# A change to a kernel

A Trainium2 kernel in Tile for eight cores. Each change is traced through the code before it is run; then its result is given, and at the end why.

## The inputs

From the reference program:

~~~python
kernel_name = 'mk_seq_postln_d1_jaxref_r8_8682ca'
_drawn_inputs = setup_float32
def setup_float32(seed: int=0):
    np.random.seed(seed)
    _w = jnp.asarray
    def _L0_attn_setup():
        import jax, jax.numpy as jnp
        import numpy as np
        import math
        B, T, E = (1, 256, 128)
        H = 16
        D = E // H
        L = 64
        key = jax.random.key(0)
        ks = jax.random.split(key, 7)
        s = lambda fan: 1.0 / math.sqrt(fan)
        return {'hidden_states': jax.random.normal(ks[0], (B, T, E), dtype=jnp.float32), 'Wq': jax.random.normal(ks[1], (E, E), dtype=jnp.float32) * s(E), 'Wk_down': jax.random.normal(ks[2], (L, E), dtype=jnp.float32) * s(E), 'Wv_down': jax.random.normal(ks[3], (L, E), dtype=jnp.float32) * s(E), 'q_to_latent': jax.random.normal(ks[4], (H, D, L), dtype=jnp.float32) * s(D), 'v_up': jax.random.normal(ks[5], (H, L, D), dtype=jnp.float32) * s(L), 'Wout': jax.random.normal(ks[6], (E, E), dtype=jnp.float32) * s(E)}
    _L0_attn_in = _L0_attn_setup()
    def _L0_ffn_setup():
        import jax, jax.numpy as jnp
        import numpy as np
        B, S, D = (4, 256, 128)
        E, H, TOP_K = (8, 256, 2)
        key = jax.random.key(0)
        k_x, k_g, k_w1, k_w2, k_w3 = jax.random.split(key, 5)
        s_d = 1.0 / np.sqrt(D)
        s_h = 1.0 / np.sqrt(H)
        return {'x': jax.random.normal(k_x, (B, S, D), dtype=jnp.float32), 'w_gate': jax.random.normal(k_g, (D, E), dtype=jnp.float32) * s_d, 'w1': jax.random.normal(k_w1, (E, D, H), dtype=jnp.float32) * s_d, 'w3': jax.random.normal(k_w3, (E, D, H), dtype=jnp.float32) * s_d, 'w2': jax.random.normal(k_w2, (E, H, D), dtype=jnp.float32) * s_h}
    _L0_ffn_in = _L0_ffn_setup()
    _d = {'L0_attn_hidden_states': _L0_attn_in['hidden_states'], 'L0_attn_Wq': _L0_attn_in['Wq'], 'L0_attn_Wk_down': _L0_attn_in['Wk_down'], 'L0_attn_Wv_down': _L0_attn_in['Wv_down'], 'L0_attn_q_to_latent': _L0_attn_in['q_to_latent'], 'L0_attn_v_up': _L0_attn_in['v_up'], 'L0_attn_Wout': _L0_attn_in['Wout'], 'L0_ffn_w_gate': _L0_ffn_in['w_gate'], 'L0_ffn_w1': _L0_ffn_in['w1'], 'L0_ffn_w3': _L0_ffn_in['w3'], 'L0_ffn_w2': _L0_ffn_in['w2']}
    _x0 = _d['L0_attn_hidden_states']
    _d['L0_attn_hidden_states'] = jax.random.normal(jax.random.fold_in(jax.random.key(0), 1), (16, 512, 128), dtype=_x0.dtype)
    del _x0
    return _d
def setup_float32(seed=0):
    import zlib
    import numpy as np
    out = dict(_drawn_inputs(seed))
    spreads = {}
    factors = {}
    for name, (base, spread) in spreads.items():
        noise = np.random.default_rng([zlib.crc32(name.encode()), seed]).standard_normal(out[name].shape)
        drawn = base * np.exp(spread * noise) if base else spread * noise
        out[name] = jnp.asarray(drawn.astype(out[name].dtype))
    for name, factor in factors.items():
        out[name] = (out[name] * factor).astype(out[name].dtype)
    return out
def setup_inputs():
    return {k: jnp.asarray(v).astype(jnp.bfloat16) for k, v in setup_float32(0).items()}
~~~

## The kernel

This version passes the check below.

~~~python
import concourse.bass as bass
import concourse.tile as tile
from concourse import mybir
BF = mybir.dt.bfloat16
F32 = mybir.dt.float32
ACT = mybir.ActivationFunctionType
ALU = mybir.AluOpType
GROUPS = [list(range(8))]
NB = 2
T = 512
H = 16
NE = 8
def input_shard_spec():
    return {"L0_attn_hidden_states": (("core_a", "core_b", "hbm"), None, None)}
def kernel(tc, ins, outs):
    nc = tc.nc
    hs = ins["L0_attn_hidden_states"]
    out = outs[0]
    with (
        tc.sbuf_pool(name="const", bufs=1) as cp,
        tc.sbuf_pool(name="work", bufs=3) as wp,
        tc.psum_pool(name="acc", bufs=1) as ap,
    ):
        warm = cp.tile([128, 512], BF, name="warm")
        nc.vector.memset(warm[:], 0.0)
        wact = cp.tile([128, 1], F32, name="wact")
        nc.scalar.activation(wact[:], warm[:, 0:1], ACT.Exp)
        identb = cp.tile([128, 128], BF, name="identb")
        nc.gpsimd.memset(identb[:], 1.0)
        nc.gpsimd.affine_select(identb[:], identb[:], pattern=[[-1, 128]], compare_op=ALU.is_equal, fill=0.0, base=0, channel_multiplier=1)
        q2l = cp.tile([128, 64], BF, name="q2l")
        nc.sync.dma_start(out=q2l[:], in_=ins["L0_attn_q_to_latent"].rearrange("h d l -> (h d) l"))
        x = [cp.tile([128, 4, 128], BF, name=f"x{b}") for b in range(NB)]
        nc.sync.dma_start(out=x[0][:].rearrange("p (f j) e -> p f j e", f=2), in_=hs[0].rearrange("(f p j) e -> p f j e", f=2, j=2))
        wkd = cp.tile([64, 128], BF, name="wkd")
        nc.sync.dma_start(out=wkd[:], in_=ins["L0_attn_Wk_down"][:, :])
        wq = cp.tile([128, 128], BF, name="wq")
        nc.sync.dma_start(out=wq[:], in_=ins["L0_attn_Wq"][:, :])
        wvd = cp.tile([64, 128], BF, name="wvd")
        nc.sync.dma_start(out=wvd[:], in_=ins["L0_attn_Wv_down"][:, :])
        vup = cp.tile([64, 16, 8], BF, name="vup")
        nc.sync.dma_start(out=vup[:], in_=ins["L0_attn_v_up"].rearrange("h l d -> l h d"))
        nc.sync.dma_start(out=x[1][:].rearrange("p (f j) e -> p f j e", f=2), in_=hs[1].rearrange("(f p j) e -> p f j e", f=2, j=2))
        wout = cp.tile([128, 128], BF, name="wout")
        nc.sync.dma_start(out=wout[:], in_=ins["L0_attn_Wout"][:, :])
        wgb = cp.tile([128, 8], BF, name="wgb")
        nc.sync.dma_start(out=wgb[:], in_=ins["L0_ffn_w_gate"][:, :])
        w1 = cp.tile([128, NE, 256], BF, name="w1")
        nc.sync.dma_start(out=w1[:], in_=ins["L0_ffn_w1"].rearrange("e d h -> d e h"))
        w3 = cp.tile([128, NE, 256], BF, name="w3")
        nc.sync.dma_start(out=w3[:], in_=ins["L0_ffn_w3"].rearrange("e d h -> d e h"))
        w2 = cp.tile([128, NE, 2, 128], BF, name="w2")
        nc.sync.dma_start(out=w2[:], in_=ins["L0_ffn_w2"].rearrange("e (c p) d -> p e c d", p=128))
        hm = cp.tile([128, 16], F32, name="hm")
        nc.gpsimd.memset(hm[:], 1.0)
        nc.gpsimd.affine_select(hm[:], hm[:], pattern=[[-8, 16]], compare_op=ALU.is_ge, fill=0.0, base=0, channel_multiplier=1)
        nc.gpsimd.affine_select(hm[:], hm[:], pattern=[[8, 16]], compare_op=ALU.is_ge, fill=0.0, base=7, channel_multiplier=-1)
        tri = cp.tile([128, 64], BF, name="tri")
        nc.gpsimd.memset(tri[:], 1.0)
        for o in (0, 64):
            nc.gpsimd.affine_select(tri[o : o + 64, :], tri[o : o + 64, :], pattern=[[1, 64]], compare_op=ALU.is_ge, fill=0.0, base=0, channel_multiplier=-1)
        vd = [cp.tile([128, 8, 8, 18], BF, name=f"vd{b}") for b in range(NB)]
        pz = [cp.tile([128, 2, 2, 2, 64], BF, name=f"pz{i}") for i in range(6)]
        xd = [cp.tile([128, 8, 2, 64], BF, name=f"xd{b}") for b in range(NB)]
        def fill_v(b):
            nc.gpsimd.memset(vd[b][:], 0.0)
            nc.gpsimd.memset(vd[b][0:64, :, :, 8:9], 1.0)
            nc.gpsimd.memset(vd[b][64:128, :, :, 17:18], 1.0)
        for t in pz:
            nc.gpsimd.memset(t[:, :, :, 0, :], 0.0)
        fill_v(0)
        km = [cp.tile([128, 8, 8, 2, 64], BF, name=f"km{b}") for b in range(NB)]
        wvT = cp.tile([128, 128], BF, name="wvT")
        wkT = cp.tile([128, 128], BF, name="wkT")
        wqT = cp.tile([128, 128], BF, name="wqT")
        woutT = cp.tile([128, 128], BF, name="woutT")
        wgh = cp.tile([128, 8], BF, name="wgh")
        wgl = cp.tile([128, 8], BF, name="wgl")
        ncs = cp.tile([128, 8], F32, name="ncs")
        onesq = cp.tile([128, 128], BF, name="onesq")
        q2lT = cp.tile([64, 128], BF, name="q2lT")
        xT = [cp.tile([128, T], BF, name=f"xT{b}") for b in range(NB)]
        qT = [cp.tile([128, T], BF, name=f"qT{b}") for b in range(NB)]
        kT = [cp.tile([128, T], BF, name=f"kT{b}") for b in range(NB)]
        pvt = [cp.tile([128, 4, 128], BF, name=f"pvt{b}") for b in range(NB)]
        x1 = [cp.tile([128, 4, 128], F32, name=f"x1{b}") for b in range(NB)]
        x1T = [cp.tile([128, T], BF, name=f"x1T{b}") for b in range(NB)]
        xg = [cp.tile([128, NE, T], BF, name=f"xg{b}") for b in range(NB)]
        gTs = [[cp.tile([128, 256], BF, name=f"gT{b}{f}") for f in range(2)] for b in range(NB)]
        expbase = cp.tile([128, 2], F32, name="expbase")
        rsall = cp.tile([128, 2, 2, 2, 16], F32, name="rsall")
        okt = cp.tile([128, 128], BF, name="okt")
        okc = cp.tile([128, 1], BF, name="okc")
        oki = cp.tile([1, 1], mybir.dt.int32, name="oki")
        ones = cp.tile([128, 1], BF, name="ones")
        eps = cp.tile([128, 1], F32, name="eps")
        neghalf = cp.tile([128, 2], F32, name="neghalf")
        identf = cp.tile([128, 128], F32, name="identf")
        iota8 = cp.tile([128, 8], F32, name="iota8")
        pools = {}
        def bank(tag="misc"):
            return ap.tile([128, 512], F32, name=tag)
        def big():
            return pools["big"].tile([128, 1024], F32, name="big")
        def tpose(dst, src, copy, ps):
            r, c = src.shape[0], src.shape[1]
            psb = ps[:].bitcast(BF)
            nc.tensor.transpose(psb[0:c, 0:r], src, identb[0:r, 0:r])
            copy(dst, psb[0:c, 0:r])
        def transpose_x(b, ps):
            psb = ps[:].bitcast(BF)
            for n in range(4):
                nc.tensor.transpose(psb[:, n * 128 : (n + 1) * 128], x[b][:, n, :], identb[:])
            return xT[b][:].rearrange("c (f p j) -> c f p j", f=2, j=2), psb[:, 0:512].rearrange("c (f j p) -> c f p j", f=2, j=2)
        def dup_x(b):
            nc.gpsimd.tensor_copy(xd[b][:], xT[b][:].rearrange("p (m s) -> p m s", m=8).unsqueeze(2).to_broadcast([128, 8, 2, 64]))
        def v_mm(b, half, tag):
            ps = bank(tag)
            for m in range(4):
                nc.tensor.matmul(ps[:, m * 128 : (m + 1) * 128], lhsT=xd[b][:, half * 4 + m, :, :].rearrange("p a s -> p (a s)"), rhs=wvT[:], start=True, stop=True)
            return ps[:].rearrange("p (m q a d) -> p m q a d", m=4, q=8, a=2)
        def v_evac(b, half, src):
            m = slice(half * 4, half * 4 + 4)
            nc.vector.tensor_copy(vd[b][0:64, m, :, 0:8], src[0:64, :, :, 0, :])
            nc.vector.tensor_copy(vd[b][64:128, m, :, 9:17], src[64:128, :, :, 1, :])
        def mask_k(b, q):
            for k in range(2):
                nc.vector.tensor_scalar(km[b][:, q, :, k, :], kT[b][:].rearrange("p (m s) -> p m s", m=8), hm[:, 2 * q + k : 2 * q + k + 1], None, op0=ALU.mult)
        def score(dst, b, q, m, t0, t1):
            nc.tensor.matmul(dst, lhsT=km[b][:, q, m, :, :].rearrange("p k s -> p (k s)"), rhs=qT[b][:, t0:t1], start=True, stop=True)
        def mask(dst, src):
            shape = list(src.shape)
            m = tri[:].unsqueeze(1)
            if len(shape) == 4:
                m = m.unsqueeze(1)
            nc.vector.tensor_tensor(dst, src, m.to_broadcast(shape), op=ALU.mult)
        slot = [0]
        normed = set()
        pvq = []
        late = []
        zn = [0]
        class Part:
            def __init__(self, b, f, held=False):
                self.b, self.f, self.acc = b, f, None
                self.held = [] if held else None
            def release(self):
                pvq.extend(self.held)
                self.held = None
            def mm(self, n, q, m, l):
                first = self.acc is None
                if first:
                    self.acc = bank("pv")
                o = self.acc[:, n * 144 + q * 18 : n * 144 + q * 18 + 18]
                nc.tensor.matmul(o, lhsT=l, rhs=vd[self.b][:, m, q, :], start=first, stop=True, skip_group_check=True)
            def normalise(self):
                rs = rsall[:, self.b, self.f, :, :]
                a4 = self.acc[:, 0:288].rearrange("p (n h d) -> p n h d", n=2, h=16)
                nc.vector.reciprocal(rs, a4[:, :, :, 8])
                for n in range(2):
                    nc.vector.tensor_tensor(
                        pvt[self.b][:, 2 * self.f + n, :].rearrange("p (h d) -> p h d", h=16),
                        a4[:, n, :, 0:8],
                        rs[:, n, :].unsqueeze(2).to_broadcast([128, 16, 8]),
                        op=ALU.mult,
                    )
                normed.add((self.b, self.f))
            def zz(self):
                zn[0] += 1
                return pz[zn[0] % 6]
            def pairs01(self, q):
                b, t = self.b, big()
                for i in range(2):
                    score(t[:, i * 256 : i * 256 + 256], b, q + i, 0, 0, 256)
                for i in range(2):
                    o = 512 + i * 256
                    score(t[:, o : o + 192], b, q + i, 1, 64, 256)
                    score(t[:, o + 192 : o + 256], b, q + i, 3, 192, 256)
                a, z = self.expo(t), self.zz()
                def masks():
                    d = a[:, 0:512].rearrange("p (i c s) -> p i c s", i=2, s=64)[:, :, 0, :]
                    mask(d, d)
                    mask(z[:, :, :, 1, :], a[:, 512:1024].rearrange("p (i c s) -> p i c s", i=2, s=64)[:, :, 0:4:3, :])
                l = []
                for i in range(2):
                    o = 512 + i * 256
                    l.append((0, q + i, 0, a[:, i * 256 : i * 256 + 128]))
                    l.append((1, q + i, 0, a[:, i * 256 + 128 : i * 256 + 256]))
                    l.append((0, q + i, 1, self.flat(z, i, 0)))
                    l.append((1, q + i, 1, a[:, o + 64 : o + 192]))
                    l.append((1, q + i, 3, self.flat(z, i, 1)))
                self.after(masks, l)
            def rest0(self):
                self.rest(2, 1, 128)
            def rest1(self):
                self.rest(6, 1, 384)
            def rest(self, m, n, t0):
                b, t = self.b, big()
                for q in range(8):
                    score(t[:, q * 128 : q * 128 + 128], b, q, m, t0, t0 + 128)
                a = self.expo(t)
                def masks():
                    d = a[:].rearrange("p (q c s) -> p q c s", q=8, s=64)[:, :, 0, :]
                    mask(d, d)
                self.after(masks, [(n, q, m, a[:, q * 128 : q * 128 + 128]) for q in range(8)])
            def below1(self, q):
                b, t = self.b, big()
                for m in range(4):
                    score(t[:, m * 256 : m * 256 + 256], b, q, m, 256, 512)
                a = self.expo(t)
                self.after(lambda: None, [(n, q, m, a[:, m * 256 + n * 128 : m * 256 + n * 128 + 128]) for n in range(2) for m in range(4)])
            def pairs1(self, q):
                b, t = self.b, big()
                for i in range(2):
                    o = i * 512
                    score(t[:, o : o + 256], b, q + i, 4, 256, 512)
                    score(t[:, o + 256 : o + 448], b, q + i, 5, 320, 512)
                    score(t[:, o + 448 : o + 512], b, q + i, 7, 448, 512)
                a, z = self.expo(t), self.zz()
                def masks():
                    v = a[:].rearrange("p (i c s) -> p i c s", i=2, s=64)
                    mask(v[:, :, 0, :], v[:, :, 0, :])
                    mask(z[:, :, :, 1, :], v[:, :, 4:8:3, :])
                l = []
                for i in range(2):
                    o = i * 512
                    l.append((0, q + i, 4, a[:, o : o + 128]))
                    l.append((1, q + i, 4, a[:, o + 128 : o + 256]))
                    l.append((0, q + i, 5, self.flat(z, i, 0)))
                    l.append((1, q + i, 5, a[:, o + 320 : o + 448]))
                    l.append((1, q + i, 7, self.flat(z, i, 1)))
                self.after(masks, l)
            def flat(self, z, i, k):
                return z[:, i, k, :, :].rearrange("p a s -> p (a s)")
            def expo(self, t):
                a = wp.tile([128, 1024], BF, name="a", bufs=14)
                last_exp[0] = nc.scalar.activation(a[:], t[:], ACT.Exp, scale=0.125)
                return a
            def after(self, masks, l):
                late.append(masks)
                ready = max(slot[0] + 4, 6)
                for x in l:
                    (pvq if self.held is None else self.held).append((ready, "mm", lambda x=x: self.mm(*x)))
                end_slot()
            def last(self):
                ready = pvq[-1][0]
                pvq.append((ready, "norm", self.normalise))
                pvq.append((ready, "gap", lambda: None))
        def run_pv(k):
            n = 0
            while pvq and n < k and pvq[0][0] <= slot[0]:
                _, kind, f = pvq[0]
                if kind != "mm" and n:
                    return
                pvq.pop(0)
                f()
                n = n + 1 if kind == "mm" else k
        def run_late(keep):
            while len(late) > keep:
                late.pop(0)()
        free = []
        last_exp = [None]
        order = mybir.DependencyInfo(mybir.DependencyClass.NoSync, mybir.DependencyReason.DATA)
        active = []
        waiting = []
        finished = set()
        def step():
            if waiting and waiting[0][0] in normed and all(free or (slot[0] - f) % 2 == 1 or slot[0] - f >= 13 for f, _, _ in active):
                key, g = waiting.pop(0)
                active.append((slot[0], key, g))
            for t in sorted(active, key=lambda t: -((slot[0] - t[0]) % 2)):
                if next(t[2], "end") == "end":
                    active.remove(t)
                    finished.add(t[1])
        def end_slot():
            step()
            run_pv(12)
            f = todo.pop(slot[0], None)
            if f is not None:
                f()
            run_late(3)
            slot[0] += 1
        todo = {}
        def layernorm(src, on_act=False):
            st = wp.tile([128, 2, 6], F32, name="st")
            mv = wp.tile([128, 2, 2], F32, name="mv")
            rstd = wp.tile([128, 2], F32, name="rstd")
            for i in range(2):
                nc.vector.bn_stats(st[:, i, :], src[:, i, :])
            for i in range(2):
                nc.vector.bn_aggr(mv[:, i, :], st[:, i, :])
            if on_act:
                nc.scalar.activation(rstd[:], mv[:, :, 1], ACT.Sqrt, bias=eps[:])
                nc.vector.reciprocal(rstd[:], rstd[:])
            else:
                nc.gpsimd.tensor_scalar(rstd[:], mv[:, :, 1], 1e-5, None, op0=ALU.add)
                nc.gpsimd.tensor_tensor(rstd[:], rstd[:], neghalf[:], op=ALU.pow)
            def scale(dst, eng):
                for i in range(2):
                    last = eng.tensor_scalar(dst[:, i, :], src[:, i, :], mv[:, i, 0:1], rstd[:, i : i + 1], op0=ALU.subtract, op1=ALU.mult)
                return last
            scale.mean = [mv[:, i, 0:1] for i in range(2)]
            scale.rstd = rstd[:]
            return scale
        def check_sums(dst):
            r = rsall[:].rearrange("p b f n h -> p (b f n h)")
            nc.vector.tensor_scalar(okt[:], r, 1e-20, None, op0=ALU.is_ge)
            nc.vector.scalar_tensor_tensor(okt[:], r, 1e20, okt[:], op0=ALU.is_le, op1=ALU.mult)
            nc.vector.tensor_reduce(dst, okt[:], axis=mybir.AxisListType.X, op=ALU.min)
        def post(b, f):
            s2 = slice(2 * f, 2 * f + 2)
            s256 = slice(256 * f, 256 * f + 256)
            psb = bank()[:].bitcast(BF)
            hT = wp.tile([128, 256], BF, name="hT")
            for n in range(2):
                nc.tensor.transpose(psb[:, n * 128 : (n + 1) * 128], pvt[b][:, 2 * f + n, :], identb[:])
            yield
            (nc.scalar.copy if free else nc.vector.tensor_copy)(hT[:], psb[:, 0:256])
            if not free:
                yield
            ps = bank()
            hTj = hT[:].rearrange("c (p j) -> c j p", j=2)
            xTj = xT[b][:, s256].rearrange("c (p j) -> c j p", j=2)
            for j in range(2):
                nc.tensor.matmul(ps[:, j * 128 : (j + 1) * 128], lhsT=hTj[:, j, :], rhs=woutT[:], start=True, stop=True)
            for j in range(2):
                o = ps[:, 256 + 8 * j : 264 + 8 * j]
                nc.tensor.matmul(o, lhsT=hTj[:, j, :], rhs=wgh[:], start=True, stop=False)
                nc.tensor.matmul(o, lhsT=hTj[:, j, :], rhs=wgl[:], start=False, stop=False)
                nc.tensor.matmul(o, lhsT=xTj[:, j, :], rhs=wgb[:], start=False, stop=True)
            yield
            r = wp.tile([128, 2, 128], F32, name="r")
            nc.vector.tensor_tensor(r[:].rearrange("p n d -> p (n d)"), x[b][:, s2, :].rearrange("p n d -> p (n d)"), ps[:, 0:256], op=ALU.add)
            lr = wp.tile([128, 2, 8], F32, name="lr")
            nc.vector.tensor_copy(lr[:].rearrange("p n e -> p (n e)"), ps[:, 256:272])
            scale = layernorm(r)
            lg = wp.tile([128, 2, 8], F32, name="lg")
            for n in range(2):
                nc.vector.scalar_tensor_tensor(lg[:, n, :], ncs[:], scale.mean[n], lr[:, n, :], op0=ALU.mult, op1=ALU.add)
            top = wp.tile([128, 2, 8], F32, name="top")
            ix = wp.tile([128, 2, 8], mybir.dt.uint16, name="ix")
            th = wp.tile([128, 2, 2], F32, name="th2")
            m1 = wp.tile([128, 2, 8], F32, name="m1")
            m2 = wp.tile([128, 2, 8], F32, name="m2")
            g = wp.tile([128, 2, 8], BF, name="g")
            ixf = wp.tile([128, 2, 2], F32, name="ixf")
            yield
            for n in range(2):
                nc.vector.max(top[:, n, :], lg[:, n, :])
            nc.vector.tensor_tensor(th[:, :, 0:1], top[:, :, 0:1], top[:, :, 1:2], op=ALU.subtract)
            on_pool = True
            if on_pool:
                nc.gpsimd.tensor_tensor(th[:, :, 0], th[:, :, 0], scale.rstd, op=ALU.mult)
                nc.gpsimd.tensor_tensor(th[:, :, 0], expbase[:], th[:, :, 0], op=ALU.pow)
            for n in range(2):
                nc.vector.max_index(ix[:, n, :], top[:, n, :], lg[:, n, :])
            nc.vector.tensor_copy(ixf[:], ix[:, :, 0:2])
            nc.vector.tensor_tensor(m1[:], iota8[:].unsqueeze(1).to_broadcast([128, 2, 8]), ixf[:, :, 0:1].to_broadcast([128, 2, 8]), op=ALU.is_equal)
            nc.vector.tensor_tensor(m2[:], iota8[:].unsqueeze(1).to_broadcast([128, 2, 8]), ixf[:, :, 1:2].to_broadcast([128, 2, 8]), op=ALU.is_equal)
            yield
            if not on_pool:
                nc.vector.tensor_tensor(th[:, :, 0], th[:, :, 0], scale.rstd, op=ALU.mult)
            scale(x1[b][:, s2, :], nc.vector)
            yield
            if not on_pool:
                nc.scalar.activation(th[:, :, 0:1], th[:, :, 0:1], ACT.Tanh, scale=0.5)
            ps = bank()
            for n in range(2):
                nc.tensor.transpose(ps[:, n * 128 : (n + 1) * 128], x1[b][:, 2 * f + n, :], identf[:])
            yield
            if on_pool:
                nc.vector.tensor_scalar(th[:, :, 0:1], th[:, :, 0:1], 1.0, None, op0=ALU.add)
                nc.vector.reciprocal(th[:, :, 0:1], th[:, :, 0:1])
                nc.vector.tensor_scalar(th[:, :, 1:2], th[:, :, 0:1], -1.0, 1.0, op0=ALU.mult, op1=ALU.add)
            else:
                nc.vector.tensor_scalar(th[:, :, 1:2], th[:, :, 0:1], -0.5, 0.5, op0=ALU.mult, op1=ALU.add)
                nc.vector.tensor_scalar(th[:, :, 0:1], th[:, :, 0:1], 0.5, 0.5, op0=ALU.mult, op1=ALU.add)
            nc.vector.tensor_tensor(m2[:], m2[:], th[:, :, 1:2].to_broadcast([128, 2, 8]), op=ALU.mult)
            nc.vector.tensor_tensor(m1[:], m1[:], th[:, :, 0:1].to_broadcast([128, 2, 8]), op=ALU.mult)
            nc.vector.tensor_tensor(g[:], m1[:], m2[:], op=ALU.add)
            nc.vector.tensor_copy(x1T[b][:, s256], ps[:, 0:256])
            if not free:
                yield
            psb = bank()[:].bitcast(BF)
            for n in range(2):
                nc.tensor.transpose(psb[0:8, n * 128 : (n + 1) * 128], g[:, n, :], identb[:])
            yield
            gT = gTs[b][f]
            nc.vector.tensor_copy(gT[0:8, :], psb[0:8, 0:256])
            gd = tc.dram_tile([8, 256], BF, name=f"gd{b}{f}")
            nc.sync.dma_start(out=gd[:], in_=gT[0:8, :])
            gb = cp.tile([128, NE, 256], BF, name=f"gb{b}{f}")
            nc.sync.dma_start(out=gb[:], in_=gd[:].partition_broadcast(128))
            for _ in range(6):
                yield
            V, P = (nc.vector, 4), (nc.gpsimd, 2)
            plan = {(0, 0): [P, P, P, P], (0, 1): [V, P, P], (1, 0): [P, P, P, P], (1, 1): [V, P, P]}[b, f]
            e = NE - sum(n for _, n in plan)
            for eng, n in plan:
                eng.tensor_tensor(xg[b][:, e : e + n, s256], gb[:, e : e + n, :], x1T[b][:, s256].unsqueeze(1).to_broadcast([128, n, 256]), op=ALU.mult)
                e += n
                yield
                if not free:
                    yield
        def up(w, b, f, e, src):
            t = pools["unit"].tile([128, 512], F32, name="unit")
            s = slice(256 * f, 256 * f + 256)
            rhs = src[b][:, s] if w is w1 else src[b][:, e, s]
            for c in range(2):
                nc.tensor.matmul(t[:, c * 256 : (c + 1) * 256], lhsT=w[:, e, c * 128 : (c + 1) * 128], rhs=rhs, start=True, stop=True)
            return t
        def down(y, e, hx):
            for j in range(2):
                for c in range(2):
                    nc.tensor.matmul(y[:, j * 128 : (j + 1) * 128], lhsT=hx[:, c * 256 + j * 128 : c * 256 + j * 128 + 128], rhs=w2[:, e, c, :], start=(e == 0 and c == 0 and j == 0), stop=(e == NE - 1 and c == 1), skip_group_check=True)
        held = []
        sync = mybir.DependencyInfo(mybir.DependencyClass.Sync, mybir.DependencyReason.DATA)
        def finish(b, f, y, eng, flags):
            w = 258 if flags else 256
            mine = cp.tile([128, w], BF, name=f"mine{b}{f}")
            every = cp.tile([128, 8, w], BF, name=f"every{b}{f}")
            r = wp.tile([128, 2, 128], F32, name="r")
            nc.vector.tensor_tensor(r[:].rearrange("p n d -> p (n d)"), x1[b][:, 2 * f : 2 * f + 2, :].rearrange("p n d -> p (n d)"), y[:, 0:256], op=ALU.add)
            if flags:
                nc.gpsimd.memset(mine[:, 257:258], 0.0)
                check_sums(mine[:, 256:257])
            scale = layernorm(r, (b, f) == (1, 1))
            yield
            scaled = scale(mine[:, 0:256].rearrange("p (n d) -> p n d", n=2), eng)
            def store():
                return nc.sync.dma_start(out=out.rearrange("(r b) (f p j) d -> b f p r (j d)", b=2, f=2, j=2)[b, f], in_=every[:, :, 0:256])
            for s in held:
                tc.add_manual_dep(s().ins, scaled.ins.name, sync, reason="store behind")
            del held[:]
            with tc.collective(replica_groups=GROUPS, shared_outs=[every[:]], sems=1) as cc:
                (recv,) = cc.sems
                cc.remote_dma_broadcast_einops(every[:], mine[:], remote_sem=recv, repeat="R p f -> S p R f")
                cc.wait_inc(recv, 16, acquire=[every[:]])
            if (b, f) == (1, 0):
                held.append(store)
            else:
                store()
            if flags:
                for _ in range(13):
                    yield
                nc.vector.tensor_reduce(okc[:], every[:, :, 256], axis=mybir.AxisListType.X, op=ALU.min)
                yield
                ps = pools["unit"].tile([128, 512], F32, name="unit")
                nc.tensor.matmul(ps[0:1, 0:1], lhsT=okc[:], rhs=ones[:], start=True, stop=True)
                yield
                nc.vector.tensor_copy(oki[:], ps[0:1, 0:1])
        def slow_attention(b):
            sel2 = cp.tile([64, 16, 64], BF, name="sel2")
            neg = cp.tile([128, 128], F32, name="neg")
            mT = cp.tile([64, T], BF, name="mT")
            nc.gpsimd.memset(sel2[:], -1.0)
            for o in (0, 32):
                nc.gpsimd.affine_select(sel2[o : o + 32, :, :], sel2[o : o + 32, :, :], pattern=[[-1, 16], [0, 64]], compare_op=ALU.is_equal, fill=0.0, base=0, channel_multiplier=1)
            nc.gpsimd.memset(neg[:], 0.0)
            nc.gpsimd.affine_select(neg[:], neg[:], pattern=[[-1, 128]], compare_op=ALU.is_ge, fill=-1e30, base=0, channel_multiplier=1)
            for n in range(4):
                mx = wp.tile([128, 16], F32, name="mx")
                hl = wp.tile([128, 64], BF, name="hl")
                nc.vector.memset(hl[:], 0.0)
                for h in range(H):
                    w = 128 * n + 128
                    ps = pools["slow"].tile([128, 512], F32, name="s")
                    nc.tensor.matmul(ps[:, 0:w], lhsT=qT[b][:, 128 * n : w], rhs=km[b][:, h // 2, 0 : 2 * n + 2, h % 2, :], start=True, stop=True)
                    nc.vector.tensor_tensor(ps[:, w - 128 : w], ps[:, w - 128 : w], neg[:], op=ALU.add)
                    nc.vector.tensor_reduce(mx[:, h : h + 1], ps[:, 0:w], axis=mybir.AxisListType.X, op=ALU.max)
                nc.vector.tensor_copy(hl[:, 0:16], mx[:])
                nc.vector.tensor_tensor(hl[:, 32:48], mx[:], hl[:, 0:16], op=ALU.subtract)
                psb = bank()[:].bitcast(BF)
                nc.tensor.transpose(psb[0:64, 0:128], hl[:], identb[:])
                nc.vector.tensor_copy(mT[:, 128 * n : 128 * n + 128], psb[0:64, 0:128])
            for f in range(2):
                p = Part(b, f)
                for q in range(8):
                    for m in range(4 * f + 4):
                        t0, t1 = max(64 * m, 256 * f), 256 * f + 256
                        c0 = t0 - 256 * f
                        ps = pools["slow"].tile([128, 512], F32, name="s")
                        nc.tensor.matmul(ps[:, c0:256], lhsT=km[b][:, q, m, :, :].rearrange("p k s -> p (k s)"), rhs=qT[b][:, t0:t1], start=True, stop=False)
                        nc.tensor.matmul(ps[:, c0:256], lhsT=sel2[:, 2 * q : 2 * q + 2, :].rearrange("p k s -> p (k s)"), rhs=mT[:, t0:t1], start=False, stop=True)
                        a = wp.tile([128, 256], BF, name="as")
                        nc.scalar.activation(a[:, c0:256], ps[:, c0:256], ACT.Exp, scale=0.125)
                        if 64 * m >= 256 * f:
                            for o in (0, 64):
                                d = a[o : o + 64, c0 : c0 + 64]
                                nc.gpsimd.affine_select(d, d, pattern=[[1, 64]], compare_op=ALU.is_ge, fill=0.0, base=0, channel_multiplier=-1)
                            if c0 % 128:
                                nc.vector.memset(a[:, c0 - 64 : c0], 0.0)
                        for n in range(c0 // 128, 2):
                            p.mm(n, q, m, a[:, 128 * n : 128 * n + 128])
                p.normalise()
        def slow():
            for b in range(NB):
                slow_attention(b)
            for b in range(NB):
                for f in range(2):
                    for _ in post(b, f):
                        pass
            for b in range(NB):
                for f in range(2):
                    y = bank("pv")
                    for e in range(NE):
                        t1 = up(w1, b, f, e, x1T)
                        u = wp.tile([128, 512], BF, name="u", bufs=6)
                        nc.scalar.activation(u[:], t1[:], ACT.Silu)
                        t3 = up(w3, b, f, e, xg)
                        hx = wp.tile([128, 512], BF, name="hx", bufs=6)
                        nc.vector.tensor_tensor(hx[:], u[:], t3[:], op=ALU.mult)
                        down(y, e, hx)
                    for _ in finish(b, f, y, nc.vector, False):
                        pass
        def first():
            fill = bank("pv")
            def keep_warm(n):
                for _ in range(n):
                    nc.tensor.matmul(fill[:, 0:256], lhsT=warm[:, 0:128], rhs=warm[:, 0:256], start=True, stop=True)
            keep_warm(8)
            tpose(q2lT[:], q2l[:], nc.vector.tensor_copy, big())
            keep_warm(3)
            ps = big()
            nc.tensor.matmul(ps[:, 0:128], lhsT=wkd[:], rhs=q2lT[:], start=True, stop=True)
            nc.vector.tensor_copy(wkT[:], ps[:, 0:128])
            dst, src = transpose_x(0, big())
            nc.vector.tensor_copy(dst[:, 0, :, :], src[:, 0, :, :])
            nc.scalar.copy(dst[:, 1, :, :], src[:, 1, :, :])
            dup_x(0)
            tpose(wqT[:], wq[:], nc.scalar.copy, big())
            keep_warm(4)
            ps = big()
            nc.tensor.matmul(ps[:, 0:512], lhsT=wkT[:], rhs=xT[0][:], start=True, stop=True)
            nc.scalar.copy(kT[0][:], ps[:, 0:512])
            ps = big()
            nc.tensor.matmul(ps[:, 0:512], lhsT=wqT[:], rhs=xT[0][:], start=True, stop=True)
            nc.scalar.copy(qT[0][:], ps[:, 0:512])
            for q in range(2):
                mask_k(0, q)
            keep_warm(9)
            for q in range(8):
                nc.gpsimd.memset(km[1][:, q, :, :, :], 0.0)
            def side0():
                ps = bank()
                nc.tensor.matmul(ps[:, 0:128], lhsT=wvd[:], rhs=vup[:].rearrange("l h d -> l (h d)"), start=True, stop=True)
                yield
                nc.vector.tensor_copy(wvT[:], ps[:, 0:128])
                yield
                va, vb = v_mm(0, 0, "misc"), v_mm(0, 1, "pv")
                yield
                v_evac(0, 0, va)
                yield
                v_evac(0, 1, vb)
                fill_v(1)
                nc.gpsimd.memset(onesq[:], 1.0)
                dst, src = transpose_x(1, bank())
                yield
                for f in range(2):
                    nc.vector.tensor_copy(dst[:, f, :, :], src[:, f, :, :])
                dup_x(1)
                yield
                ps = bank()
                nc.tensor.matmul(ps[:], lhsT=wkT[:], rhs=xT[1][:], start=True, stop=True)
                yield
                nc.vector.tensor_copy(kT[1][:], ps[:])
                for h in range(H):
                    s8 = slice(8 * h, 8 * h + 8)
                    nc.sync.dma_start(out=km[1][s8, h // 2, :, h % 2, :], in_=kT[1][s8, :].rearrange("p (m s) -> p m s", m=8))
                yield
                ps = bank()
                nc.tensor.matmul(ps[:], lhsT=wqT[:], rhs=xT[1][:], start=True, stop=True)
                yield
                nc.vector.tensor_copy(qT[1][:], ps[:])
                yield
                va = v_mm(1, 0, "misc")
                yield
                v_evac(1, 0, va)
                yield
                va = v_mm(1, 1, "misc")
                yield
                v_evac(1, 1, va)
                yield
                ps = bank()
                nc.tensor.matmul(ps[:, 128:136], lhsT=wout[:], rhs=wgb[:], start=True, stop=True)
                nc.tensor.matmul(ps[:, 144:152], lhsT=onesq[:], rhs=wgb[:], start=True, stop=True)
                tpose(woutT[:], wout[:], nc.vector.tensor_copy, ps)
                nc.vector.tensor_copy(wgh[:], ps[:, 128:136])
                nc.vector.tensor_tensor(wgl[:], ps[:, 128:136], wgh[:], op=ALU.subtract)
                nc.vector.tensor_scalar(ncs[:], ps[:, 144:152], -1.0, None, op0=ALU.mult)
                nc.gpsimd.memset(neghalf[:], -0.5)
                nc.gpsimd.memset(eps[:], 1e-5)
                nc.gpsimd.memset(ones[:], 1.0)
                nc.gpsimd.memset(expbase[:], 0.36787944117144233)
                nc.gpsimd.tensor_copy(identf[:], identb[:])
                nc.gpsimd.iota(iota8[:], pattern=[[1, 8]], base=0, channel_multiplier=0, allow_small_or_imprecise_dtypes=True)
            normed.add("go")
            waiting.append(("go", side0()))
            for b, f in ((0, 0), (0, 1), (1, 0), (1, 1)):
                waiting.append(((b, f), post(b, f)))
            for k, l in ((0, (2, 3)), (1, (4,)), (2, (5,)), (3, (6,)), (4, (7,))):
                todo[k] = lambda l=l: [mask_k(0, q) for q in l]
        def attention0():
            p, p1 = Part(0, 0), Part(0, 1, held=True)
            for q in range(0, 8, 2):
                if q < 6:
                    p1.below1(q // 2)
                p.pairs01(q)
            p.rest0()
            p.last()
            p1.release()
            p1.pairs1(0)
            for q in range(3, 8):
                p1.below1(q)
                if q % 2 == 1:
                    p1.pairs1(q - 1)
            p1.rest1()
            p1.last()
        def attention1():
            p = Part(1, 0)
            for q in range(0, 8, 2):
                p.pairs01(q)
            p.rest0()
            p.last()
            p = Part(1, 1)
            p.rest1()
            for q in range(0, 8, 2):
                if q == 6:
                    p.pairs1(q)
                p.below1(q)
                p.below1(q + 1)
                if q != 6:
                    p.pairs1(q)
            p.last()
        def second():
            pend = []
            ys = {}
            def run_down(keep):
                while len(pend) > keep:
                    b, f, e, hx = pend.pop(0)
                    if e == 0:
                        ys[b, f] = bank("pv")
                    down(ys[b, f], e, hx)
                    if e == NE - 1:
                        last = (b, f) == (1, 1)
                        active.append((-100, ("out", b, f), finish(b, f, ys[b, f], nc.vector if last else nc.gpsimd, (b, f) == (0, 0))))
            def half_slot():
                slot[0] += 1
                run_late(0)
                run_pv(100)
                step()
            def multiply(b, f, e, u):
                while (b, f) not in finished:
                    half_slot()
                t3 = up(w3, b, f, e, xg)
                hx = wp.tile([128, 512], BF, name="hx", bufs=6)
                if e % 2 == 1 and (b, f, e) != (1, 1, NE - 1):
                    h3 = wp.tile([128, 512], BF, name="h3", bufs=4)
                    nc.scalar.copy(h3[:], t3[:])
                    nc.vector.tensor_tensor(hx[:], u[:], h3[:], op=ALU.mult)
                else:
                    nc.vector.tensor_tensor(hx[:], u[:], t3[:], op=ALU.mult)
                pend.append((b, f, e, hx))
                run_down(2)
            prev = None
            for b, f in ((0, 0), (0, 1), (1, 0), (1, 1)):
                for e in range(NE):
                    t1 = up(w1, b, f, e, x1T)
                    u = wp.tile([128, 512], BF, name="u", bufs=6)
                    tc.add_manual_dep(nc.scalar.activation(u[:], t1[:], ACT.Silu).ins, last_exp[0].ins.name, order, reason="order")
                    half_slot()
                    if prev is not None:
                        multiply(*prev)
                    prev = (b, f, e, u)
            multiply(*prev)
            nc.scalar.activation(wact[:], eps[:], ACT.Sqrt)
            run_down(0)
            while active:
                half_slot()
        E = mybir.EngineType
        with tc.psum_pool(name="big", bufs=3) as pools["big"]:
            with tc.manual_schedule(engines={E.PE, E.DVE, E.Activation}):
                first()
                attention0()
            with tc.manual_schedule(engines={E.PE, E.DVE, E.Activation, E.Pool}):
                attention1()
        with tc.psum_pool(name="unit", bufs=6, reuse_waits="tile") as pools["unit"]:
            with tc.manual_schedule(engines={E.Activation, E.Pool}):
                free.append(1)
                second()
        with tc.psum_pool(name="slow", bufs=2) as pools["slow"], tc.psum_pool(name="units", bufs=4) as pools["unit"]:
            ok = nc.values_load(oki[:], min_val=0, max_val=128)
            with tc.If(ok != 128):
                slow()
~~~

## The check

Each version is built for the chip and then run in the instruction-level simulator with its race detector on. The run must end, and the outputs must be finite and agree with the reference within bounds. A version can fail by a data race, a semaphore race, a deadlock, NaN or inf, wrong values, a read of memory that it has not written, or a refusal by the build. The simulator fills memory that was never written with NaN and refuses most reads of bytes that still belong to an earlier tile. Tile gives a tile its slot at its first write; tiles of one tag take their slots in the order in which the code first writes them, while other ready work may be reordered; a deadlock over slots is found when the kernel is built. The race detector takes semaphore waits and drains, with what follows from them, as order. Queue order serves between TensorE's matmuls and transposes, except in the row-tile case below; on another engine it does not order a compute instruction's write after an earlier compute instruction's read, whatever the distance. It also counts as data races, when nothing orders them, two engines on one PSUM bank and 32-partition quadrant, reads included; two matmuls from different row tiles of one tiling mode into one bank and quadrant; and two Pool instructions in which different Q7 cores both read or both write the same 16 partitions, the cores being counted from each operand's start partition. A wait on an engine's compute instruction covers its earlier compute instructions. Most reads of SBUF or PSUM bytes last written under another tensor's name are refused, padding included.

## Change 1, to the kernel above

~~~diff
--- before.py
+++ after.py
@@ -559,6 +559,8 @@
                     nc.vector.tensor_copy(dst[:, f, :, :], src[:, f, :, :])
                 dup_x(1)
                 yield
+                yield
+                yield
                 ps = bank()
                 nc.tensor.matmul(ps[:], lhsT=wkT[:], rhs=xT[1][:], start=True, stop=True)
                 yield
~~~

### Trace

1. The diff has a single hunk. In `side0`, after `dup_x(1)` and its `yield`, two bare `yield`s are added. Nothing is allocated, no shape or index changes, and no semaphore is named. Every later segment of `side0` moves two steps later: kT[1], the km[1] DMAs, qT[1], vd[1], and the last segment, which writes woutT, wgh, wgl, ncs, neghalf, eps, ones, expbase, identf and iota8. The PSUM tag "misc" (bufs=1) is used in those segments.

2. Slot clock. Each `after` calls `end_slot`, which runs `step()` first and then `run_pv(12)`. `side0` is popped at slot 0 and advanced in the same step, so segment k runs at slot k.
   - Before the change: kT matmul 6, kT copy 7, qT matmul 8, qT copy 9, v_mm(1,0) 10, evac 11, v_mm(1,1) 12, evac 13, final segment 14.
   - After the change: 6 and 7 are empty, kT 8 and 9, qT 10 and 11, v_mm(1,0) 12, evac 13, v_mm(1,1) 14, evac 15, final segment 16.

3. Does attention1 read batch 1's operands too early? The slots of attention0 are:
   - below1(0) 0, pairs01(0) 1, below1(1) 2, pairs01(2) 3, below1(2) 4, pairs01(4) 5, pairs01(6) 6, rest0 7, pairs1(0) 8;
   - the q=3..7 loop takes 9 to 16, and rest1 takes 17.

   The first score of attention1 is at slot 18. km[1] is issued at 9, qT[1] at 11, and the last vd[1] write at 15. All of them come earlier in code order, so `score(t[:, i * 256 : i * 256 + 256], b, q + i, 0, 0, 256)` finds its writers. This suspicion is closed.

4. Does any `post` generator need the final segment before slot 16? `post(0, 0)` starts once (0,0) is in `normed`. With `ready = max(slot[0] + 4, 6)`, Part(0,0) queues these:
   - slot 1: 10 matmuls, ready 6;
   - slot 3: 10, ready 7;
   - slot 5: 10, ready 9;
   - slot 6: 10, ready 10;
   - rest0 at slot 7: 8, ready 11;
   - norm and gap: ready 11.

   Part(0,1) is held until `p1.release()`, which comes after `p.last()`, so nothing is queued ahead of these. `run_pv(12)` drains 10 at slot 6, 10 at 7, none at 8, 10 at 9, 10 at 10 and 8 at 11. There norm meets `if kind != "mm" and n: return`. At slot 12 norm runs, and `normed.add((0, 0))` happens after that slot's step.

5. At slot 13 the step tests `(slot[0] - f) % 2 == 1 or slot[0] - f >= 13` with f=0 for `side0`. 13 satisfies both, so a live `side0` does not hold `post(0, 0)` back, and it starts at 13. The gate never asks whether `side0` has finished.

6. Trips of `post(0, 0)`, with `free` empty: segment 0 (transposes of pvt) at 13; segment 1 (hT copy, then the extra yield) at 14; segment 2 at 15; segment 3 at 16. Segment 2 issues `rhs=woutT[:]`, `rhs=wgh[:]` and `rhs=wgl[:]`. Before the change the final segment of `side0` ran at 14, one slot ahead. Now it runs at 16, one slot behind.

7. Does the order inside a step rescue it? At slot 15 `side0` has offset 15 (odd) and goes first, but its segment is only `v_evac(1, 1, va)`. Then `post` issues segment 2. Other writers of woutT: `tpose(woutT[:], wout[:], ...)` is the only one in the printed code. wgh and wgl are also written only in that segment, and no memset covers them. So three constant tiles are read in code order before any write, and no dependency can point to a later write.

8. Slot 16: `post` has offset 3 (odd) and runs first. `layernorm(r)` reads `neghalf[:]` and the lg instruction reads `ncs[:]`, both still unwritten; `side0` writes them afterwards in the same step. These are the same fault again.

9. Remaining place, tag "misc". At 13 `v_evac(1, 0, va)` runs before `post`'s first bank. At 14 the hT copy comes before v_mm(1,1)'s bank. At 15 the evac comes before `post`'s ps, and at 16 `post` reads ps before `side0` takes its bank. The banks turn over in reader-then-writer order, so no slot cycle arises from this tag.

10. Weighing: the read of woutT by the out-projection matmul at slot 15 is certain, because generator stepping is fixed Python order, and it precedes every other fault. woutT also has no slot before its first write, so a builder might report it in another form; the plain description is a read of memory never written. NaN or a build cycle is a less likely label. The forecast is failure by unwritten read.

Verdict before the run: it reads memory that it has not written, or goes out of bounds (chance of passing: 3 in 100).

### Result

The version read memory that it had not written, or went out of bounds.

~~~text
concourse.bass_interp.WorkerFailure: Worker process crashed during simulation: 1 (exit code 1), 2 (exit code 1), 3 (exit code 1), 4 (exit code 1), 5 (exit code 1), 6 (exit code 1), 7 (exit code 1), 8 (exit code 1)
Worker 1 raised RuntimeError: Attempt to read data for sbuf tensor woutT_166 (id: 38) accessed memory that's uninitialized
(The other workers' errors are in this exception's `raised`, and on stderr.)
~~~

## Trying a fix

Steps 6 and 7 found this fault: the message's `woutT_166` (id: 38), reported by worker 1, is `rhs=woutT[:]` at slot 15. The weight segment must precede segment 2 of `post(0, 0)`; the slots that the two `yield`s emptied can hold it, which also covers step 8's `ncs` and `neghalf`.

~~~diff
--- before.py
+++ after.py
@@ -561,26 +561,4 @@
                 yield
                 yield
-                yield
-                ps = bank()
-                nc.tensor.matmul(ps[:], lhsT=wkT[:], rhs=xT[1][:], start=True, stop=True)
-                yield
-                nc.vector.tensor_copy(kT[1][:], ps[:])
-                for h in range(H):
-                    s8 = slice(8 * h, 8 * h + 8)
-                    nc.sync.dma_start(out=km[1][s8, h // 2, :, h % 2, :], in_=kT[1][s8, :].rearrange("p (m s) -> p m s", m=8))
-                yield
-                ps = bank()
-                nc.tensor.matmul(ps[:], lhsT=wqT[:], rhs=xT[1][:], start=True, stop=True)
-                yield
-                nc.vector.tensor_copy(qT[1][:], ps[:])
-                yield
-                va = v_mm(1, 0, "misc")
-                yield
-                v_evac(1, 0, va)
-                yield
-                va = v_mm(1, 1, "misc")
-                yield
-                v_evac(1, 1, va)
-                yield
                 ps = bank()
                 nc.tensor.matmul(ps[:, 128:136], lhsT=wout[:], rhs=wgb[:], start=True, stop=True)
@@ -596,4 +574,25 @@
                 nc.gpsimd.tensor_copy(identf[:], identb[:])
                 nc.gpsimd.iota(iota8[:], pattern=[[1, 8]], base=0, channel_multiplier=0, allow_small_or_imprecise_dtypes=True)
+                yield
+                ps = bank()
+                nc.tensor.matmul(ps[:], lhsT=wkT[:], rhs=xT[1][:], start=True, stop=True)
+                yield
+                nc.vector.tensor_copy(kT[1][:], ps[:])
+                for h in range(H):
+                    s8 = slice(8 * h, 8 * h + 8)
+                    nc.sync.dma_start(out=km[1][s8, h // 2, :, h % 2, :], in_=kT[1][s8, :].rearrange("p (m s) -> p m s", m=8))
+                yield
+                ps = bank()
+                nc.tensor.matmul(ps[:], lhsT=wqT[:], rhs=xT[1][:], start=True, stop=True)
+                yield
+                nc.vector.tensor_copy(qT[1][:], ps[:])
+                yield
+                va = v_mm(1, 0, "misc")
+                yield
+                v_evac(1, 0, va)
+                yield
+                va = v_mm(1, 1, "misc")
+                yield
+                v_evac(1, 1, va)
             normed.add("go")
             waiting.append(("go", side0()))
~~~

The segment now runs at slot 7, six slots before `post(0, 0)` starts, and kT[1] stays at slot 8. Its inputs `wout`, `wgb` and `onesq` are written by then. Its "misc" bank follows the xT[1] copies of slot 5 and is read out before slot 8, so no slot cycle appears. `side0` ends at slot 15 with the last vd[1] copy, before `post` takes its bank. The main risk is an order effect on the queues; it looks small. Chance of passing: 92 in 100.

The patched version passed the check.

The pass confirms that `side0`'s weight segment at slot 7 cures the fault, `ncs` and `neghalf` included; the patched version was not run on a chip. The two `yield`s and every delay they give the kT, qT and vd[1] segments stay. Only the weight segment loses its delay, and its instructions now stand ahead of the kT matmul in code order. Another place to mend is the gate in `step`, which could ask for `"go"` in `finished` before it starts a `post` generator; `side0` itself would have to be exempt, or it would never start. This was not tried.

## Why change 1 failed

The rule is one of emission order: a read emitted before a tile's writer gets no dependency on that writer from Tile. The generators are stepped in fixed Python order while the code is traced, so their slots decide which instruction is emitted first. Only the count of yields protected these lines before the change.

A chip would be harmed too, though not run: the matmul would multiply leftover SBUF bytes, with the transposed weights written only afterwards.

The trace in hindsight. The forecast was right, and by the real cause. Steps 4 to 7 decided it, and they hold.

Step 10 left open whether the builder would object first. The message settles that: the kernel built, and all eight workers stopped in simulation.

The further faults in step 8 are absent from the patched version, which emits the writes of `neghalf` and `ncs` at slot 7, ahead of their reads at slot 16. The failing run stopped before it could show them.

To carry over. When yields are added to a generator that is stepped against another, number the segments of both and compare the slot of each read with the slots of the writes that it needs, including the order within one step.
